# A change to a kernel

A Trainium2 kernel in raw Bass. Each change is traced through the code before it is run; then its result is given, and at the end why.

## The inputs

The reference program's inputs, by name, type and shape:

~~~text
x: float32 [16, 128, 256]
ctx_2048: float32 [16, 128, 256]
L0_attn_wq: float32 [256, 256]
L0_attn_wk: float32 [256, 256]
L0_attn_wv: float32 [256, 256]
L0_attn_wo: float32 [256, 256]
L0_attn_inv_freq: float32 [8]
L0_xattn_time_decay: float32 [256]
L0_xattn_time_first: float32 [256]
L0_ffn_w1: float32 [704, 256]
L0_ffn_w2: float32 [704, 256]
L0_ffn_w3: float32 [256, 704]
~~~

## The kernel

This version passes the check below. Parts that the changes do not touch are left out, as marked.

~~~python
from contextlib import ExitStack
import concourse.bass as bass
from concourse import mybir
ALU = mybir.AluOpType
ACT = mybir.ActivationFunctionType
AX = mybir.AxisListType
F32 = mybir.dt.float32
BF16 = mybir.dt.bfloat16
P = 128
TILES = 16
C = 256
HALVES = C // P
HEADS = 16
HD = C // HEADS
HH = HD // 2
PAD = 32
QUADS = P // PAD
BT = 4
BLK = BT * HEADS
MASK_ROWS = HD + BT
HIDDEN = 704
FH = HIDDEN // 2
FCH = 6
TP1 = P + 1
EPS = 1e-5
FLOOR = 1e-5
QMAX = 127.0
MAGIC = 12582912.0
NEG_BIG = -1e30
NEG_INIT = -1e38
SCALE = 1.0 / HD ** 0.5
TWO_PI_A = 6.28125
TWO_PI_B = 0.0019350051879882812
TWO_PI_C = 3.019916050561733e-07
INV_TWO_PI = 0.15915494309189535
PI_BELOW = 3.1415925
DEPTH = 4
LOOP_FROM, LOOP_TO = DEPTH + 2, TILES
STEPS = TILES + DEPTH
class Tile:
    def __init__(self, j, c):
        self.t = 2 * j + c
        self.pair = j + c // 2
        self.slot = c % 2
def wait(eng, sem, count):
    if isinstance(count, int) and count <= 0:
        return
    eng.wait_ge(sem, count)
def carry(eng, sem, count):
    eng.wait_ge(sem, count)
def run_steps(eng, step, ahead=0):
    def straight(s):
        step(lambda d: Tile(0, s - d) if 0 <= s - d < TILES else None)
    for s in range(LOOP_FROM):
        straight(s)
    loop_to = LOOP_TO - 2 * ahead
    with eng.Fori(LOOP_FROM // 2, loop_to // 2) as j:
        for u in range(2):
            step(lambda d: Tile(j, u - d))
    for s in range(loop_to, STEPS):
        straight(s)
def on(tile, stage, *which):
    if tile is not None:
        stage(tile, *which)
class Due:
    def __init__(self):
        self.begun = set()
    def __call__(self, what, tile):
        if tile is None or what in self.begun:
            return False
        self.begun.add(what)
        return True
def decoder_layer(nc, x_in, xT_in, ctxT_in, wqkv_in, wo_in, w1_in, w2_in, w3_in,
                  freq_in, decay_in, first_in, ident_in, pads_in, pos_in, out):
    with ExitStack() as ctx:
        def sb(name, shape, dt=F32):
            return ctx.enter_context(nc.sbuf_tensor(name, shape, dt))
        def ps(name, shape):
            return ctx.enter_context(nc.psum_tensor(name, shape, F32))
        def sem(name):
            return ctx.enter_context(nc.semaphore(name))
# ... lines 82 to 102 left out
        cos_t = sb("cos_t", [P, HH])
        sin_half = sb("sin_half", [P, HH])
        decay = sb("decay", [P, HALVES])
        neg_w = sb("neg_w", [P, HALVES])
        u_bias = sb("u_bias", [P, HALVES])
        w_tab = sb("w_tab", [P, HALVES, TP1])
        eps = sb("eps", [P, 1])
        minus_half = sb("minus_half", [P, 1])
        magic = sb("magic", [P, 1])
# ... lines 112 to 114 left out
        ctxT = [sb(f"ctxT{i}", [P, HALVES, P]) for i in range(2)]
# ... lines 116 to 137 left out
        x1 = [sb(f"x1_{i}", [P, C]) for i in range(2)]
        x2 = [sb(f"x2_{i}", [P, C]) for i in range(2)]
        y_out = sb("y_out", [P, C])
        k_t = sb("k_t", [P, HALVES, TP1])
        pp = sb("pp", [P, HALVES, TP1])
        k_wu = sb("k_wu", [P, 2, HALVES, P])
        gap = sb("gap", [P, 2, HALVES, P])
        gap_cut = sb("gap_cut", [P, 2, 2, HALVES, P])
        ex = sb("ex", [P, 2, 2, HALVES, TP1])
        e1b, e2b = (ex[:, i, 0, :, :] for i in range(2))
        e1, e2 = (ex[:, i, 1, :, 1:TP1] for i in range(2))
        e2v = sb("e2v", [P, HALVES, TP1])
        aa = sb("aa", [P, HALVES, TP1])
        bb = sb("bb", [P, HALVES, TP1])
        num1 = sb("num1", [P, HALVES, P])
        num2 = sb("num2", [P, HALVES, P])
        num = sb("num", [P, HALVES, P])
        den1 = sb("den1", [P, HALVES, P])
        den = sb("den", [P, HALVES, P])
        den_rec = sb("den_rec", [P, HALVES, P])
        yT = sb("yT", [P, HALVES, P])
        amax_x = sb("amax_x", [P, 1])
# ... lines 160 to 184 left out
        ps_kT = ps_yT = ps_w[:, 0:C]
# ... lines 186 to 191 left out
        ld_wkv = sem("ld_wkv")
# ... lines 193 to 197 left out
        consts = sem("consts")
# ... lines 199 to 201 left out
        sines = sem("sines")
        rope_ready = sem("rope_ready")
        decay_exp = sem("decay_exp")
        tables = sem("tables")
        w_sums = sem("w_sums")
        w_total = sem("w_total")
        w_scales = sem("w_scales")
# ... lines 209 to 244 left out
        out_ready = sem("out_ready")
        ln_done = [x1_ready, x2_ready, out_ready]
        k_turned = sem("k_turned")
        k_ready = sem("k_ready")
        k_wu_ready = sem("k_wu_ready")
        pp_done = sem("pp_done")
        gap_done = sem("gap_done")
        cut = [sem(f"cut{i}") for i in range(2)]
        wkv_exped = [sem(f"wkv_exped{i}") for i in range(2)]
        e2v_ready = sem("e2v_ready")
        aa_done = sem("aa_done")
        bb_done = sem("bb_done")
        num1_done = sem("num1_done")
        num2_done = sem("num2_done")
        den1_done = sem("den1_done")
        den_done = sem("den_done")
        den_recips = sem("den_recips")
        num_done = sem("num_done")
        y_ready = sem("y_ready")
        y_turned = sem("y_turned")
        amax_x_done = sem("amax_x_done")
# ... lines 266 to 286 left out
        down_done = sem("down_done")
        weight_pairs = [(w12_raw[:, :, 0, :], w12[:, :, 0, :]), (w12_raw[:, :, 1, :], w12[:, :, 1, :]),
                        (w3_raw[:], w3[:])]
        N_CONST = 10
        block = ctx.enter_context(nc.Block())
        @block.sync
        def _(sp):
            def load_xT(k):
                wait(sp, v_projected, k.t - 1)
                sp.dma_start(xT[k.slot][:], xT_in[bass.ds(k.t, 1)].rearrange("o p h n -> (o p) h n")
                             ).then_inc(ld_xT[k.slot], 16)
            def load_ctx(k):
                wait(sp, e2v_ready, k.t - 1)
                wait(sp, num2_done, k.t - 1)
                sp.dma_start(ctxT[k.slot][:], ctxT_in[bass.ds(k.t, 1)].rearrange("o p h n -> (o p) h n")
                             ).then_inc(ld_ctx[k.slot], 16)
            def load_x(k):
                wait(sp, res_done[0], k.t - 1)
                sp.dma_start(x_res[k.slot][:], x_in[bass.ds(k.t, 1)].rearrange("o p c -> (o p) c")
                             ).then_inc(ld_x[k.slot], 16)
            def store(k):
                wait(sp, out_ready, k.t + 1)
                sp.dma_start(out[bass.ds(k.t, 1)].rearrange("o p c -> (o p) c"), y_out[:]
                             ).then_inc(stored, 16)
            load_xT(Tile(0, 0))
            for h in range(HALVES):
                sp.dma_start(wqkv[:, h, :], wqkv_in[h * P:(h + 1) * P, :]).then_inc(ld_wqkv[h], 16)
            sp.dma_start(ident[:], ident_in).then_inc(ld_masks, 16)
            sp.dma_start(wo[:], wo_in.rearrange("(h p) n -> p h n", p=P)).then_inc(ld_wo, 16)
            def load_ffn_weights():
                for i, w in enumerate((w1_in, w2_in)):
                    sp.dma_start(w12_raw[:, :, i, :], w.rearrange("(h p) n -> p h n", p=P)).then_inc(ld_ffn, 16)
                full = HIDDEN // P
                sp.wait_ge(w3_cleared, 1)
                sp.dma_start(w3_raw[:, 0:full, :],
                             w3_in[0:full * P, :].rearrange("(k p) n -> p k n", p=P)).then_inc(ld_ffn, 16)
                sp.dma_start(w3_raw[0:HIDDEN - full * P, full, :], w3_in[full * P:HIDDEN, :]).then_inc(ld_ffn, 16)
            due = Due()
            def step(at):
                if due("FFN weights", at(1)):
                    load_ffn_weights()
                on(at(-1), load_xT)
                on(at(1), load_ctx)
                on(at(1), load_x)
                on(at(4), store)
            run_steps(sp, step, 1)
            sp.wait_ge(stored, 16 * TILES)
# ... lines 334 to 336 left out
            def turn(dst, src, **kw):
                return mm(dst, src, ident[:], start=True, stop=True, is_transpose=True, **kw)
# ... lines 339 to 346 left out
            def project_v(k):
                wait(pe, v_blocks, k.t)
                for h in range(HALVES):
                    last = mm(ps_v, xT[k.slot][:, h, :], wqkv[:, h, 2 * C:3 * C], start=h == 0, stop=h == 1)
                last.then_inc(v_projected, 1)
            def block_v(k):
                wait(pe, v_dmajor, k.t + 1)
                for jj in range(4):
                    last = turn(ps_vt[:, jj * P:(jj + 1) * P], vD[:, jj * P:(jj + 1) * P])
                last.then_inc(v_blocked, 1)
# ... lines 357 to 405 left out
            def turn_attn(k):
                wait(pe, attn_ready, k.t + 1)
                for h in range(HALVES):
                    last = turn(ps_aT[:, h * P:(h + 1) * P], attn[:, h * P:(h + 1) * P])
                last.then_inc(attn_turned, 1)
            def project_out(k):
                wait(pe, attnT_ready, k.t + 1)
                for h in range(HALVES):
                    last = mm(ps_wo, attnT[:, h, :], wo[:, h, :], start=h == 0, stop=h == 1)
                last.then_inc(wo_done, 1)
# ... lines 416 to 421 left out
            def turn_y(k):
                wait(pe, y_ready, k.t + 1)
                for h in range(HALVES):
                    last = turn(ps_yT[:, h * P:(h + 1) * P], yT[:, h, :])
                last.then_inc(y_turned, 1)
# ... lines 427 to 450 left out
            def down(k):
                wait(pe, hqT_ready, k.t + 1)
                for c in range(FCH):
                    last = mm(ps_b[:, 0:C], hqT[:, c, :], w3[:, c, :], start=c == 0, stop=c == FCH - 1)
                last.then_inc(down_done, 1)
            def sum_weights():
                pe.wait_ge(w_sums, 3)
                mm(ps_a[:, 0:3], ones[:], wsum[:], start=True, stop=True).then_inc(w_total, 1)
            due = Due()
            def step(at):
                on(at(0), project_qk)
                if due("constants", at(0)):
                    for ready, count in ((ld_masks, 32), (consts, N_CONST), (dve_consts, 3), (ld_wo, 16)):
                        pe.wait_ge(ready, count)
                on(at(2), turn_k)
                on(at(1), shift)
                on(at(4), turn_hq)
                on(at(0), project_v)
                on(at(4), down)
                on(at(1), weigh_v, 0)
                on(at(3), turn_xq)
                on(at(1), weigh_v, 1)
                if due("ternary weights", at(3)):
                    pe.wait_ge(ffn_ready, 1)
                on(at(3), up, 0)
                on(at(0), score)
                if due("weight sums", at(0)):
                    sum_weights()
                on(at(1), turn_attn)
                on(at(3), up, 1)
                on(at(1), project_out)
                on(at(0), block_v)
                on(at(2), turn_y)
            run_steps(pe, step)
        @block.scalar
        def _(act):
# ... lines 487 to 489 left out
            act.dma_start(pads[:], pads_in).then_inc(ld_masks, 16)
            act.dma_start(decay[:], decay_in).then_inc(ld_wkv, 16)
            act.dma_start(u_bias[:], first_in).then_inc(ld_wkv, 16)
            act.wait_ge(angle, 7)
            fn(sin_t[:], ang[:], ACT.Sin).then_inc(sines, 1)
            fn(sin_half[:], ang[:], ACT.Sin, scale=0.5).then_inc(sines, 1)
            act.wait_ge(ld_wkv, 32)
            fn(neg_w[:], decay[:], ACT.Exp).then_inc(decay_exp, 1)
            def copy_v(k):
                wait(act, v_projected, k.t + 1)
                wait(act, v_dmajor, k.t)
                fn(v_pad[:, :, 0:HD], ps_v.rearrange("p (h d) -> p h d", d=HD), ACT.Copy).then_inc(v_copied, 1)
            def copy_v_blocks(k):
                wait(act, v_blocked, k.t + 1)
                wait(act, heads_out, k.t - 1)
                fn(v_blk[k.slot][:], ps_vt[:].rearrange("p (j g d) -> p j g d", j=4, g=QUADS),
                   ACT.Copy).then_inc(v_blocks, 1)
            def exp_scores(k, bank):
                wait(act, shifted, 2 * k.t + 1 + bank)
                wait(act, heads_out, k.t)
                fn(probs[:, bank, :], ps_s[:, bank, :], ACT.Exp, scale=SCALE).then_inc(exped[bank], 1)
            def copy_attn(k):
                wait(act, attn_turned, k.t + 1)
                wait(act, wo_done, k.t)
                fn(attnT[:], ps_aT.rearrange("p (h n) -> p h n", h=HALVES),
                   ACT.Copy).then_inc(attnT_ready, 1)
            def copy_k(k):
                wait(act, k_turned, k.t + 1)
                wait(act, pp_done, k.t)
                fn(k_t[:, :, 1:TP1], ps_kT.rearrange("p (h n) -> p h n", h=HALVES), ACT.Copy).then_inc(k_ready, 1)
            def copy_k_wu(k):
                wait(act, k_turned, k.t + 1)
                wait(act, gap_done, k.t)
                for kind, tab in enumerate((neg_w, u_bias)):
                    for h in range(HALVES):
                        last = fn(k_wu[:, kind, h, :], ps_kT[:, h * P:(h + 1) * P], ACT.Identity,
                                  bias=tab[:, h:h + 1])
                last.then_inc(k_wu_ready, 1)
            def exp_gaps(k, i):
                wait(act, cut[i], k.t + 1)
                if i == 0:
                    wait(act, bb_done, k.t)
                    wait(act, den1_done, k.t)
                    wait(act, num1_done, k.t)
                else:
                    wait(act, e2v_ready, k.t)
                    wait(act, den_done, k.t)
                    wait(act, num2_done, k.t)
                fn(ex[:, i, :, :, 1:TP1].rearrange("p w h n -> p (w h) n"),
                   gap_cut[:, i].rearrange("p w h n -> p (w h) n"), ACT.Exp, scale=1.0 - 2.0 * i
                   ).then_inc(wkv_exped[i], 1)
            def scale_x(k):
                wait(act, s_x_ready, k.t + 1)
                wait(act, xq_turned, k.t)
                fn(xq32[:], x2[k.slot][:], ACT.Identity, bias=magic[:], scale=s_x[:]).then_inc(x_scaled, 1)
            def copy_xq(k):
                wait(act, xq_turned, k.t + 1)
                wait(act, up_done, 2 * k.t)
                fn(xqT[:], ps_a[:, 0:C].rearrange("p (h n) -> p h n", h=HALVES), ACT.Identity,
                   bias=neg_magic[:]).then_inc(xqT_ready, 1)
# ... lines 550 to 555 left out
            def copy_up(k, half):
                wait(act, up_done, 2 * k.t + 1 + half)
                wait(act, hid_done, 2 * k.t + half - 1)
                fn(up_s[half][:], ps_b[:, 0:FH], ACT.Copy).then_inc(up_copied, 1)
# ... lines 560 to 573 left out
            def round_weights():
                act.wait_ge(w_scales, 2)
                for i, (raw, dst) in enumerate(weight_pairs):
                    fn(raw, raw, ACT.Identity, bias=magic[:], scale=wrec[:, i:i + 1]).then_inc(w_rounded, 1)
            def scale_h(k):
                wait(act, s_h_ready, k.t + 1)
                wait(act, hq_turned, k.t)
                fn(hq32[:, 0:HIDDEN], hid[:], ACT.Identity, bias=magic[:], scale=s_h[:]).then_inc(h_scaled, 1)
            def copy_hq(k):
# ... lines 583 to 585 left out
                fn(hqT[:, 4:6, :], ps_b[:, C:2 * C].rearrange("p (c n) -> p c n", n=P), ACT.Identity,
                   bias=neg_magic[:]).then_inc(hqT_ready, 1)
            act.wait_ge(consts, N_CONST)
            act.wait_ge(decay_exp, 1)
            act.wait_ge(dve_consts, 3)
            due = Due()
            def step(at):
                on(at(2), layernorm, 0)
                on(at(4), scale_h)
                on(at(2), copy_k_wu)
                on(at(2), copy_k)
                on(at(3), layernorm, 1)
                if due("rounding", at(1)):
                    round_weights()
                on(at(1), exp_scores, 0)
                on(at(4), copy_hq)
                on(at(1), exp_scores, 1)
                on(at(0), copy_v)
                on(at(3), scale_x)
                on(at(2), exp_gaps, 0)
                on(at(3), copy_xq)
                on(at(2), exp_gaps, 1)
                on(at(3), tanh_gate, 0)
                on(at(3), copy_up, 0)
                on(at(1), copy_attn)
                on(at(3), tanh_gate, 1)
                on(at(3), copy_up, 1)
                on(at(0), copy_v_blocks)
                on(at(4), layernorm, 2)
            run_steps(act, step)
        @block.gpsimd
        def _(pool):
            g = nc.gpsimd
            g.memset(hq32[:, HIDDEN:FCH * P], MAGIC).then_inc(consts, 1)
            g.memset(k_t[:, :, 0:1], NEG_INIT).then_inc(consts, 1)
            g.memset(ex[:].rearrange("p i w h n -> p (i w h) n")[:, :, 0:1], 0.0).then_inc(consts, 1)
            g.memset(e2v[:, :, 0:1], 0.0).then_inc(consts, 1)
            g.memset(eps[:], EPS).then_inc(consts, 1)
            g.memset(minus_half[:], -0.5).then_inc(consts, 1)
            g.memset(ones[:], 1.0).then_inc(consts, 1)
            pool.wait_ge(ld_masks, 32)
            g.tensor_copy(qk_rot[:, 0:HEADS, HD:PAD], pads[:, 0:1, :].broadcast_to([P, HEADS, HD])).then_inc(consts, 1)
            g.tensor_copy(qk_rot[:, HEADS:, HD:PAD], pads[:, 1:2, :].broadcast_to([P, HEADS, HD])).then_inc(consts, 1)
            g.tensor_copy(v_pad[:, :, HD:PAD], pads[:, 2:3, :].broadcast_to([P, HEADS, HD])).then_inc(consts, 1)
            pool.wait_ge(consts, N_CONST)
            def rotate(k):
                wait(pool, rope_products, k.t + 1)
                wait(pool, qk_dmajor, k.t)
                g.tensor_tensor(qk_rot[:, :, 0:HH], qk_cos[:, :, 0, :], qk_sin[:, :, 1, :], ALU.subtract)
                g.tensor_tensor(qk_rot[:, :, HH:HD], qk_sin[:, :, 0, :], qk_cos[:, :, 1, :],
                                ALU.add).then_inc(rotated, 1)
            def gaps(k):
                wait(pool, pp_done, k.t + 1)
                wait(pool, k_wu_ready, k.t + 1)
                for i in range(2):
                    wait(pool, cut[i], k.t)
                g.tensor_tensor(gap[:], pp[:, :, 0:P].unsqueeze(1).broadcast_to([P, 2, HALVES, P]), k_wu[:],
                                ALU.subtract).then_inc(gap_done, 1)
            def weigh_ctx(k):
                wait(pool, wkv_exped[1], k.t + 1)
                wait(pool, ld_ctx[k.slot], 16 * (k.pair + 1))
                wait(pool, aa_done, k.t)
                g.tensor_tensor(e2v[:, :, 1:TP1], e2b[:, :, 1:TP1], ctxT[k.slot][:],
                                ALU.mult).then_inc(e2v_ready, 1)
            def numerator_ctx(k):
                wait(pool, wkv_exped[1], k.t + 1)
                wait(pool, num_done, k.t)
                wait(pool, ld_ctx[k.slot], 16 * (k.pair + 1))
                g.tensor_tensor(num2[:], e2, ctxT[k.slot][:], ALU.mult).then_inc(num2_done, 1)
            def denominator(k):
                wait(pool, den1_done, k.t + 1)
                wait(pool, den_recips, k.t)
                g.tensor_tensor(den[:], e2, den1[:], ALU.add).then_inc(den_done, 1)
            def add_num(k):
                wait(pool, num1_done, k.t + 1)
                wait(pool, num2_done, k.t + 1)
                wait(pool, y_ready, k.t)
                g.tensor_tensor(num[:], num1[:], num2[:], ALU.add).then_inc(num_done, 1)
            def divide(k):
                wait(pool, num_done, k.t + 1)
                wait(pool, den_recips, k.t + 1)
                wait(pool, y_turned, k.t)
                g.tensor_tensor(yT[:], num[:], den_rec[:], ALU.mult).then_inc(y_ready, 1)
            def inv_std(k, i):
                wait(pool, mv_done[i], k.t + 1)
                g.tensor_tensor(var_eps[i][:], mv[i][:, 1:2], eps[:], ALU.add).then_inc(eps_added[i], 1)
                wait(pool, eps_added[i], k.t + 1)
                wait(pool, ln_done[i], k.t)
                g.tensor_tensor(rstd[i][:], var_eps[i][:], minus_half[:], ALU.pow).then_inc(rstd_done[i], 1)
                carry(pool, consts, N_CONST)
                wait(pool, rstd_done[i], k.t + 1)
                g.tensor_scalar(nmr[i][:], mv[i][:, 0:1], rstd[i][:], -1.0, ALU.mult, ALU.mult
                                ).then_inc(nmr_done[i], 1)
# ... lines 679 to 694 left out
            def ternary_weights():
                for i, (raw, dst) in enumerate(weight_pairs):
                    pool.wait_ge(w_cut, i + 1)
                    last = g.tensor_scalar(dst, raw, -MAGIC, 1.0, ALU.add, ALU.mult)
                last.then_inc(ffn_ready, 1)
            due = Due()
            def step(at):
                on(at(0), rotate)
                on(at(2), gaps)
                if due("weight scales", at(3)):
                    pool.wait_ge(w_scales, 5)
                on(at(3), ffn_scales)
                on(at(2), weigh_ctx)
                on(at(2), numerator_ctx)
                on(at(2), denominator)
                on(at(3), hidden, 0)
                on(at(2), add_num)
                on(at(4), inv_std, 2)
                on(at(2), divide)
                on(at(3), hidden, 1)
                if due("ternary weights", at(1)):
                    ternary_weights()
                on(at(1), inv_std, 0)
                on(at(2), inv_std, 1)
            run_steps(pool, step)
        @block.vector
        def _(dve):
# ... lines 722 to 734 left out
            dve.wait_ge(angle, 6)
            v.tensor_scalar(ang[:], ang[:], PI_BELOW, -PI_BELOW, ALU.min, ALU.max).then_inc(angle, 1)
            dve.wait_ge(sines, 2)
            v.tensor_tensor(cos_t[:], sin_half[:], sin_half[:], ALU.mult).then_inc(rope_ready, 1)
            dve.wait_ge(rope_ready, 1)
            v.tensor_scalar(cos_t[:], cos_t[:], -2.0, 1.0, ALU.mult, ALU.add).then_inc(rope_ready, 1)
            dve.wait_ge(rope_ready, 2)
            dve.wait_ge(ld_masks, 32)
            v.tensor_scalar(neg_eye[:].rearrange("p a b -> p (a b)"), ident[:], -1.0, None,
                            ALU.mult).then_inc(dve_consts, 1)
            groups = 4 * HEADS
            def rope(k):
# ... lines 747 to 753 left out
            def to_dmajor(k):
                wait(dve, rotated, k.t + 1)
                wait(dve, scores, k.t - 1)
                v.transpose(qkD[k.slot][:].rearrange("p q (t h) -> p q h t", h=HEADS),
                            qk_rot[:].rearrange("p (q h) d -> p q h d", q=2)).then_inc(qk_dmajor, 1)
            def v_to_dmajor(k):
                wait(dve, v_copied, k.t + 1)
                wait(dve, v_blocked, k.t)
                v.transpose(vD[:].rearrange("p (t h) -> p h t", h=HEADS), v_pad[:]).then_inc(v_dmajor, 1)
# ... lines 763 to 768 left out
            def max_rows(k):
                wait(dve, quad_maxed, k.t + 1)
                wait(dve, lo_ready, k.t)
                v.tensor_reduce(row_max[:], quad_max[:], AX.X, ALU.max).then_inc(maxed, 1)
            def max_hi_part(k):
                wait(dve, maxed, k.t + 1)
                wait(dve, shifted, 2 * k.t)
                v.tensor_copy(max_hi[:], row_max[:]).then_inc(hi_ready, 1)
            def max_lo_part(k):
                wait(dve, hi_ready, k.t + 1)
                v.tensor_tensor(max_lo[:], row_max[:], max_hi[:], ALU.subtract).then_inc(lo_ready, 1)
            def heads_to_tokens(k):
                wait(dve, heads_out, k.t + 1)
                wait(dve, attn_ready, k.t)
                v.transpose(o_tok[:], ps_o[:].rearrange("p (t h) -> p h t", h=HEADS)
                            ).then_inc(o_tokens, 1)
            def recip_sums(k):
                wait(dve, o_tokens, k.t + 1)
                v.reciprocal(o_rec[:], o_tok[:, :, HD]).then_inc(o_recips, 1)
# ... lines 788 to 806 left out
            def moments(k, i):
                wait(dve, res_done[i], k.t + 1)
                v.bn_stats(stats[i][:], res[i][:]).then_inc(stats_done[i], 1)
# ... lines 810 to 812 left out
                wait(dve, nmr_done[i], k.t)
                v.bn_aggr(mv[i][:], stats[i][:]).then_inc(mv_done[i], 1)
            def flat(t):
                return t[:].rearrange("p h n -> p (h n)")
            def scan_pp(k):
                wait(dve, k_ready, k.t + 1)
                wait(dve, gap_done, k.t)
                v.tensor_tensor_scan(flat(pp), flat(w_tab), flat(k_t), NEG_INIT, ALU.add, ALU.max
                                     ).then_inc(pp_done, 1)
            def cut_gap(k, i):
                wait(dve, gap_done, k.t + 1)
                wait(dve, wkv_exped[i], k.t)
                if i == 0:
                    v.tensor_scalar(gap_cut[:, 0], gap[:], 0.0, NEG_INIT, ALU.min, ALU.max).then_inc(cut[0], 1)
                else:
                    v.tensor_scalar(gap_cut[:, 1], gap[:], 0.0, -NEG_INIT, ALU.max, ALU.min).then_inc(cut[1], 1)
            def scan_bb(k):
                for i in range(2):
                    wait(dve, wkv_exped[i], k.t + 1)
                wait(dve, den1_done, k.t)
                v.tensor_tensor_scan(flat(bb), e1b.rearrange("p h n -> p (h n)"),
                                     e2b.rearrange("p h n -> p (h n)"), 0.0,
                                     ALU.mult, ALU.add).then_inc(bb_done, 1)
            def scan_aa(k):
                wait(dve, e2v_ready, k.t + 1)
                wait(dve, num1_done, k.t)
                v.tensor_tensor_scan(flat(aa), e1b.rearrange("p h n -> p (h n)"), flat(e2v), 0.0,
                                     ALU.mult, ALU.add).then_inc(aa_done, 1)
            def numerator_state(k):
                wait(dve, aa_done, k.t + 1)
                wait(dve, num_done, k.t)
                v.tensor_tensor(num1[:], e1, aa[:, :, 0:P], ALU.mult).then_inc(num1_done, 1)
            def denominator_part(k):
                wait(dve, bb_done, k.t + 1)
                wait(dve, den_done, k.t)
                v.tensor_tensor(den1[:], e1, bb[:, :, 0:P], ALU.mult).then_inc(den1_done, 1)
            def recip_den(k):
                wait(dve, den_done, k.t + 1)
                wait(dve, y_ready, k.t)
                v.reciprocal(den_rec[:], den[:]).then_inc(den_recips, 1)
            def amax_of_x(k):
                wait(dve, x2_ready, k.t + 1)
                wait(dve, c_x_done, k.t)
                v.tensor_reduce(amax_x[:], x2[k.slot][:], AX.X, ALU.max, apply_absolute_value=True
                                ).then_inc(amax_x_done, 1)
# ... lines 858 to 862 left out
            def recip_x(k):
                wait(dve, c_x_done, k.t + 1)
                wait(dve, x_scaled, k.t)
                v.reciprocal(s_x[:], c_x[:]).then_inc(s_x_ready, 1)
# ... lines 867 to 881 left out
            def recip_h(k):
                wait(dve, c_h_done, k.t + 1)
                wait(dve, s_h_ready, k.t)
                v.reciprocal(rec_h[:], c_h[:]).then_inc(rec_h_done, 1)
            def scale_of_h(k):
                wait(dve, rec_h_done, k.t + 1)
                wait(dve, h_scaled, k.t)
                v.tensor_scalar(s_h[:], rec_h[:], s_h0[:], QMAX, ALU.mult, ALU.mult).then_inc(s_h_ready, 1)
            def scale_of_out(k):
                wait(dve, c_h_done, k.t + 1)
                wait(dve, res_done[2], k.t)
                v.tensor_scalar(s_out[:], c_h[:], k_down[:], None, ALU.mult).then_inc(s_out_ready, 1)
            def wkv_tables():
                dve.wait_ge(decay_exp, 1)
                v.memset(w_tab[:, :, 0:1], NEG_INIT).then_inc(tables, 1)
                v.tensor_scalar(w_tab[:, :, 1:TP1], neg_w[:].unsqueeze(2).broadcast_to([P, HALVES, P]), -1.0,
                                None, ALU.mult).then_inc(tables, 1)
                dve.wait_ge(tables, 2)
            def weight_sums():
                dve.wait_ge(ld_ffn, 64)
                dve.wait_ge(consts, N_CONST)
                for i, (raw, dst) in enumerate(weight_pairs):
                    v.tensor_reduce(wsum[:, i:i + 1], raw, AX.XY, ALU.add, apply_absolute_value=True
                                    ).then_inc(w_sums, 1)
            def cut_weights(i):
                raw, dst = weight_pairs[i]
                dve.wait_ge(w_rounded, i + 1)
                v.tensor_scalar(raw, raw, MAGIC + 1.0, MAGIC - 1.0, ALU.min, ALU.max).then_inc(w_cut, 1)
            def weight_scales():
                dve.wait_ge(w_total, 1)
                v.tensor_scalar(wmean[:], ps_a[:, 0:3], 1.0 / (HIDDEN * C), FLOOR, ALU.mult, ALU.max
                                ).then_inc(w_scales, 1)
                dve.wait_ge(w_scales, 1)
                v.reciprocal(wrec[:], wmean[:]).then_inc(w_scales, 1)
                for dst, i, s in ((k_gate, 0, 0.5), (k_up, 1, 1.0), (k_down, 2, 1.0 / QMAX)):
                    v.tensor_scalar(dst[:], wmean[:, i:i + 1], s, None, ALU.mult).then_inc(w_scales, 1)
            due = Due()
            def step(at):
                if due("weight sums", at(1)):
                    weight_sums()
                    wkv_tables()
                on(at(2), normalise)
                on(at(3), numerator_state)
                on(at(3), recip_den)
                if due("weight scales", at(1)):
                    weight_scales()
                if due("last cut", at(2)):
                    cut_weights(2)
                on(at(1), max_quads)
                on(at(4), gate_up, 1)
                on(at(2), residual, 0)
                on(at(2), moments, 0)
                on(at(1), max_rows)
                on(at(2), mean_var, 0)
                on(at(4), amax_of_h)
                on(at(4), floor_h)
                on(at(3), residual, 1)
                on(at(4), recip_h)
                on(at(1), max_hi_part)
                on(at(4), scale_of_h)
                on(at(3), moments, 1)
                on(at(1), max_lo_part)
                on(at(4), scale_of_out)
                on(at(3), mean_var, 1)
                on(at(0), rope)
                on(at(2), scan_pp)
                on(at(3), amax_of_x)
                on(at(3), floor_x)
                on(at(3), recip_x)
                if due("first cuts", at(1)):
                    cut_weights(0)
                    cut_weights(1)
                on(at(0), to_dmajor)
                on(at(2), cut_gap, 0)
                on(at(4), residual, 2)
                on(at(2), cut_gap, 1)
                on(at(0), v_to_dmajor)
                on(at(4), moments, 2)
                on(at(1), heads_to_tokens)
                on(at(2), scan_bb)
                on(at(1), recip_sums)
                on(at(2), denominator_part)
                on(at(4), mean_var, 2)
                on(at(3), gate_up, 0)
                on(at(2), scan_aa)
            run_steps(dve, step)
_OUT = (TILES, P, C)
def kernel(x, ctx_2048, L0_attn_wq, L0_attn_wk, L0_attn_wv, L0_attn_wo, L0_attn_inv_freq,
           L0_xattn_time_decay, L0_xattn_time_first, L0_ffn_w1, L0_ffn_w2, L0_ffn_w3):
    import numpy as np
    import concourse.bacc as bacc
    from concourse.bass_utils import run_bass_kernel_spmd
    x = np.asarray(x)
    def channels_first(a):
        return np.asarray(a).reshape(TILES, P, HALVES, P).transpose(0, 3, 2, 1)
    def evens_first(w):
        return np.asarray(w).reshape(HEADS, HH, 2, C).transpose(0, 2, 1, 3).reshape(C, C)
    def by_half(p):
        return np.asarray(p).reshape(HALVES, P).T
    token = np.arange(P) % BT
    pads = np.zeros((P, 3, HD), np.float32)
    for r in range(BT):
        pads[:, 0, r] = token == r
        pads[:, 1, r] = np.where(token == r, 0.0, NEG_BIG)
    pads[:, 2, 0] = 1.0
    arrays = {
        "x_in": x,
        "xT_in": channels_first(x),
        "ctxT_in": channels_first(ctx_2048),
        "wqkv_in": np.concatenate([evens_first(L0_attn_wq), evens_first(L0_attn_wk),
                                   np.asarray(L0_attn_wv)], axis=0).T,
        "wo_in": np.asarray(L0_attn_wo).T,
        "w1_in": np.asarray(L0_ffn_w1).T,
        "w2_in": np.asarray(L0_ffn_w2).T,
        "w3_in": np.asarray(L0_ffn_w3).T,
        "freq_in": np.broadcast_to(np.asarray(L0_attn_inv_freq), (P, HH)),
        "decay_in": by_half(L0_xattn_time_decay),
        "first_in": by_half(L0_xattn_time_first),
        "ident_in": np.eye(P, dtype=np.float32),
        "pads_in": pads,
        "pos_in": np.arange(P, dtype=np.float32).reshape(P, 1),
    }
    nc = bacc.Bacc("TRN2", target_bir_lowering=False, num_devices=1)
    args = []
    for name in arrays:
        arrays[name] = np.ascontiguousarray(arrays[name])
        args.append(nc.dram_tensor(name, arrays[name].shape, mybir.dt.from_np(arrays[name].dtype),
                                   kind="ExternalInput").ap())
    args.append(nc.dram_tensor("out", _OUT, F32, kind="ExternalOutput").ap())
    decoder_layer(nc, *args)
    r = run_bass_kernel_spmd(nc, [arrays], core_ids=[0])
    return r.results[0]["out"]
~~~

## The check

Each version is built for the chip and then run in the instruction-level simulator with its race detector on. The run must end, and the outputs must be finite and agree with the reference within bounds. A version can fail by a data race, a semaphore race, a deadlock, NaN or inf, wrong values, a read of memory that it has not written, or a refusal by the build. The simulator fills memory that was never written with NaN and refuses most reads of bytes that still belong to an earlier tile. The race detector takes semaphore waits and drains, with what follows from them, as order. Queue order serves between TensorE's matmuls and transposes, except in the row-tile case below; on another engine it does not order a compute instruction's write after an earlier compute instruction's read, whatever the distance. It also counts as data races, when nothing orders them, two engines on one PSUM bank and 32-partition quadrant, reads included; two matmuls from different row tiles of one tiling mode into one bank and quadrant; and two Pool instructions in which different Q7 cores both read or both write the same 16 partitions, the cores being counted from each operand's start partition. A wait on an engine's compute instruction covers its earlier compute instructions. Most reads of SBUF or PSUM bytes last written under another tensor's name are refused, padding included.

## Change 1, to the kernel above

~~~diff
--- before.py
+++ after.py
@@ -27,7 +27,7 @@
 QMAX = 127.0
 MAGIC = 12582912.0
 NEG_BIG = -1e30
-NEG_INIT = -1e38
+U_CUT = 60.0
 SCALE = 1.0 / HD ** 0.5
 TWO_PI_A = 6.28125
 TWO_PI_B = 0.0019350051879882812
@@ -103,9 +103,12 @@
         cos_t = sb("cos_t", [P, HH])
         sin_half = sb("sin_half", [P, HH])
         decay = sb("decay", [P, HALVES])
-        neg_w = sb("neg_w", [P, HALVES])
+        rate = sb("rate", [P, HALVES])
+        w_step = sb("w_step", [P, HALVES])
+        u_past = sb("u_past", [P, HALVES])
+        u_now = sb("u_now", [P, HALVES])
         u_bias = sb("u_bias", [P, HALVES])
-        w_tab = sb("w_tab", [P, HALVES, TP1])
+        w_tab = sb("w_tab", [P, 2, HALVES, TP1])
         eps = sb("eps", [P, 1])
         minus_half = sb("minus_half", [P, 1])
         magic = sb("magic", [P, 1])
@@ -138,22 +141,10 @@
         x1 = [sb(f"x1_{i}", [P, C]) for i in range(2)]
         x2 = [sb(f"x2_{i}", [P, C]) for i in range(2)]
         y_out = sb("y_out", [P, C])
-        k_t = sb("k_t", [P, HALVES, TP1])
-        pp = sb("pp", [P, HALVES, TP1])
-        k_wu = sb("k_wu", [P, 2, HALVES, P])
-        gap = sb("gap", [P, 2, HALVES, P])
-        gap_cut = sb("gap_cut", [P, 2, 2, HALVES, P])
-        ex = sb("ex", [P, 2, 2, HALVES, TP1])
-        e1b, e2b = (ex[:, i, 0, :, :] for i in range(2))
-        e1, e2 = (ex[:, i, 1, :, 1:TP1] for i in range(2))
-        e2v = sb("e2v", [P, HALVES, TP1])
-        aa = sb("aa", [P, HALVES, TP1])
-        bb = sb("bb", [P, HALVES, TP1])
-        num1 = sb("num1", [P, HALVES, P])
-        num2 = sb("num2", [P, HALVES, P])
-        num = sb("num", [P, HALVES, P])
-        den1 = sb("den1", [P, HALVES, P])
-        den = sb("den", [P, HALVES, P])
+        past = sb("past", [P, 2, HALVES, TP1])
+        now = sb("now", [P, 2, HALVES, P])
+        state = sb("state", [P, 2, HALVES, TP1])
+        frac = sb("frac", [P, 2, HALVES, P])
         den_rec = sb("den_rec", [P, HALVES, P])
         yT = sb("yT", [P, HALVES, P])
         amax_x = sb("amax_x", [P, 1])
@@ -202,6 +193,7 @@
         sines = sem("sines")
         rope_ready = sem("rope_ready")
         decay_exp = sem("decay_exp")
+        u_cuts = sem("u_cuts")
         tables = sem("tables")
         w_sums = sem("w_sums")
         w_total = sem("w_total")
@@ -245,21 +237,12 @@
         out_ready = sem("out_ready")
         ln_done = [x1_ready, x2_ready, out_ready]
         k_turned = sem("k_turned")
-        k_ready = sem("k_ready")
-        k_wu_ready = sem("k_wu_ready")
-        pp_done = sem("pp_done")
-        gap_done = sem("gap_done")
-        cut = [sem(f"cut{i}") for i in range(2)]
-        wkv_exped = [sem(f"wkv_exped{i}") for i in range(2)]
-        e2v_ready = sem("e2v_ready")
-        aa_done = sem("aa_done")
-        bb_done = sem("bb_done")
-        num1_done = sem("num1_done")
-        num2_done = sem("num2_done")
-        den1_done = sem("den1_done")
-        den_done = sem("den_done")
+        k_exped = sem("k_exped")
+        ctx_past = sem("ctx_past")
+        ctx_now = sem("ctx_now")
+        scanned = sem("scanned")
+        frac_done = sem("frac_done")
         den_recips = sem("den_recips")
-        num_done = sem("num_done")
         y_ready = sem("y_ready")
         y_turned = sem("y_turned")
         amax_x_done = sem("amax_x_done")
@@ -287,7 +270,7 @@
         down_done = sem("down_done")
         weight_pairs = [(w12_raw[:, :, 0, :], w12[:, :, 0, :]), (w12_raw[:, :, 1, :], w12[:, :, 1, :]),
                         (w3_raw[:], w3[:])]
-        N_CONST = 10
+        N_CONST = 9
         block = ctx.enter_context(nc.Block())
         @block.sync
         def _(sp):
@@ -296,8 +279,8 @@
                 sp.dma_start(xT[k.slot][:], xT_in[bass.ds(k.t, 1)].rearrange("o p h n -> (o p) h n")
                              ).then_inc(ld_xT[k.slot], 16)
             def load_ctx(k):
-                wait(sp, e2v_ready, k.t - 1)
-                wait(sp, num2_done, k.t - 1)
+                wait(sp, ctx_past, k.t - 1)
+                wait(sp, ctx_now, k.t - 1)
                 sp.dma_start(ctxT[k.slot][:], ctxT_in[bass.ds(k.t, 1)].rearrange("o p h n -> (o p) h n")
                              ).then_inc(ld_ctx[k.slot], 16)
             def load_x(k):
@@ -494,7 +477,9 @@
             fn(sin_t[:], ang[:], ACT.Sin).then_inc(sines, 1)
             fn(sin_half[:], ang[:], ACT.Sin, scale=0.5).then_inc(sines, 1)
             act.wait_ge(ld_wkv, 32)
-            fn(neg_w[:], decay[:], ACT.Exp).then_inc(decay_exp, 1)
+            fn(rate[:], decay[:], ACT.Exp).then_inc(decay_exp, 1)
+            act.wait_ge(decay_exp, 1)
+            fn(w_step[:], rate[:], ACT.Exp, scale=-1.0).then_inc(decay_exp, 1)
             def copy_v(k):
                 wait(act, v_projected, k.t + 1)
                 wait(act, v_dmajor, k.t)
@@ -513,31 +498,15 @@
                 wait(act, wo_done, k.t)
                 fn(attnT[:], ps_aT.rearrange("p (h n) -> p h n", h=HALVES),
                    ACT.Copy).then_inc(attnT_ready, 1)
-            def copy_k(k):
+            def exp_k(k):
                 wait(act, k_turned, k.t + 1)
-                wait(act, pp_done, k.t)
-                fn(k_t[:, :, 1:TP1], ps_kT.rearrange("p (h n) -> p h n", h=HALVES), ACT.Copy).then_inc(k_ready, 1)
-            def copy_k_wu(k):
-                wait(act, k_turned, k.t + 1)
-                wait(act, gap_done, k.t)
-                for kind, tab in enumerate((neg_w, u_bias)):
+                wait(act, scanned, k.t)
+                wait(act, frac_done, k.t)
+                wait(act, ctx_now, k.t)
+                for dst, tab in ((past[:, 0, :, 1:TP1], u_past), (now[:, 0], u_now)):
                     for h in range(HALVES):
-                        last = fn(k_wu[:, kind, h, :], ps_kT[:, h * P:(h + 1) * P], ACT.Identity,
-                                  bias=tab[:, h:h + 1])
-                last.then_inc(k_wu_ready, 1)
-            def exp_gaps(k, i):
-                wait(act, cut[i], k.t + 1)
-                if i == 0:
-                    wait(act, bb_done, k.t)
-                    wait(act, den1_done, k.t)
-                    wait(act, num1_done, k.t)
-                else:
-                    wait(act, e2v_ready, k.t)
-                    wait(act, den_done, k.t)
-                    wait(act, num2_done, k.t)
-                fn(ex[:, i, :, :, 1:TP1].rearrange("p w h n -> p (w h) n"),
-                   gap_cut[:, i].rearrange("p w h n -> p (w h) n"), ACT.Exp, scale=1.0 - 2.0 * i
-                   ).then_inc(wkv_exped[i], 1)
+                        last = fn(dst[:, h, :], ps_kT[:, h * P:(h + 1) * P], ACT.Exp, bias=tab[:, h:h + 1])
+                last.then_inc(k_exped, 1)
             def scale_x(k):
                 wait(act, s_x_ready, k.t + 1)
                 wait(act, xq_turned, k.t)
@@ -586,14 +555,13 @@
                 fn(hqT[:, 4:6, :], ps_b[:, C:2 * C].rearrange("p (c n) -> p c n", n=P), ACT.Identity,
                    bias=neg_magic[:]).then_inc(hqT_ready, 1)
             act.wait_ge(consts, N_CONST)
-            act.wait_ge(decay_exp, 1)
+            act.wait_ge(u_cuts, 3)
             act.wait_ge(dve_consts, 3)
             due = Due()
             def step(at):
                 on(at(2), layernorm, 0)
                 on(at(4), scale_h)
-                on(at(2), copy_k_wu)
-                on(at(2), copy_k)
+                on(at(2), exp_k)
                 on(at(3), layernorm, 1)
                 if due("rounding", at(1)):
                     round_weights()
@@ -602,9 +570,7 @@
                 on(at(1), exp_scores, 1)
                 on(at(0), copy_v)
                 on(at(3), scale_x)
-                on(at(2), exp_gaps, 0)
                 on(at(3), copy_xq)
-                on(at(2), exp_gaps, 1)
                 on(at(3), tanh_gate, 0)
                 on(at(3), copy_up, 0)
                 on(at(1), copy_attn)
@@ -617,9 +583,8 @@
         def _(pool):
             g = nc.gpsimd
             g.memset(hq32[:, HIDDEN:FCH * P], MAGIC).then_inc(consts, 1)
-            g.memset(k_t[:, :, 0:1], NEG_INIT).then_inc(consts, 1)
-            g.memset(ex[:].rearrange("p i w h n -> p (i w h) n")[:, :, 0:1], 0.0).then_inc(consts, 1)
-            g.memset(e2v[:, :, 0:1], 0.0).then_inc(consts, 1)
+            g.memset(past[:].rearrange("p i h n -> p (i h) n")[:, :, 0:1], 0.0).then_inc(consts, 1)
+            g.memset(w_tab[:].rearrange("p i h n -> p (i h) n")[:, :, 0:1], 0.0).then_inc(consts, 1)
             g.memset(eps[:], EPS).then_inc(consts, 1)
             g.memset(minus_half[:], -0.5).then_inc(consts, 1)
             g.memset(ones[:], 1.0).then_inc(consts, 1)
@@ -634,38 +599,30 @@
                 g.tensor_tensor(qk_rot[:, :, 0:HH], qk_cos[:, :, 0, :], qk_sin[:, :, 1, :], ALU.subtract)
                 g.tensor_tensor(qk_rot[:, :, HH:HD], qk_sin[:, :, 0, :], qk_cos[:, :, 1, :],
                                 ALU.add).then_inc(rotated, 1)
-            def gaps(k):
-                wait(pool, pp_done, k.t + 1)
-                wait(pool, k_wu_ready, k.t + 1)
-                for i in range(2):
-                    wait(pool, cut[i], k.t)
-                g.tensor_tensor(gap[:], pp[:, :, 0:P].unsqueeze(1).broadcast_to([P, 2, HALVES, P]), k_wu[:],
-                                ALU.subtract).then_inc(gap_done, 1)
-            def weigh_ctx(k):
-                wait(pool, wkv_exped[1], k.t + 1)
+            def weigh_past(k):
+                wait(pool, k_exped, k.t + 1)
                 wait(pool, ld_ctx[k.slot], 16 * (k.pair + 1))
-                wait(pool, aa_done, k.t)
-                g.tensor_tensor(e2v[:, :, 1:TP1], e2b[:, :, 1:TP1], ctxT[k.slot][:],
-                                ALU.mult).then_inc(e2v_ready, 1)
-            def numerator_ctx(k):
-                wait(pool, wkv_exped[1], k.t + 1)
-                wait(pool, num_done, k.t)
+                wait(pool, scanned, k.t)
+                g.tensor_tensor(past[:, 1, :, 1:TP1], past[:, 0, :, 1:TP1], ctxT[k.slot][:],
+                                ALU.mult).then_inc(ctx_past, 1)
+            def weigh_now(k):
+                wait(pool, k_exped, k.t + 1)
                 wait(pool, ld_ctx[k.slot], 16 * (k.pair + 1))
-                g.tensor_tensor(num2[:], e2, ctxT[k.slot][:], ALU.mult).then_inc(num2_done, 1)
-            def denominator(k):
-                wait(pool, den1_done, k.t + 1)
+                wait(pool, frac_done, k.t)
+                g.tensor_tensor(now[:, 1], now[:, 0], ctxT[k.slot][:], ALU.mult).then_inc(ctx_now, 1)
+            def add_now(k):
+                wait(pool, scanned, k.t + 1)
+                wait(pool, ctx_now, k.t + 1)
                 wait(pool, den_recips, k.t)
-                g.tensor_tensor(den[:], e2, den1[:], ALU.add).then_inc(den_done, 1)
-            def add_num(k):
-                wait(pool, num1_done, k.t + 1)
-                wait(pool, num2_done, k.t + 1)
                 wait(pool, y_ready, k.t)
-                g.tensor_tensor(num[:], num1[:], num2[:], ALU.add).then_inc(num_done, 1)
+                g.tensor_tensor(frac[:].rearrange("p i h n -> p (i h) n"),
+                                state[:].rearrange("p i h n -> p (i h) n")[:, :, 0:P],
+                                now[:].rearrange("p i h n -> p (i h) n"), ALU.add).then_inc(frac_done, 1)
             def divide(k):
-                wait(pool, num_done, k.t + 1)
+                wait(pool, frac_done, k.t + 1)
                 wait(pool, den_recips, k.t + 1)
                 wait(pool, y_turned, k.t)
-                g.tensor_tensor(yT[:], num[:], den_rec[:], ALU.mult).then_inc(y_ready, 1)
+                g.tensor_tensor(yT[:], frac[:, 1], den_rec[:], ALU.mult).then_inc(y_ready, 1)
             def inv_std(k, i):
                 wait(pool, mv_done[i], k.t + 1)
                 g.tensor_tensor(var_eps[i][:], mv[i][:, 1:2], eps[:], ALU.add).then_inc(eps_added[i], 1)
@@ -700,17 +657,13 @@
             due = Due()
             def step(at):
                 on(at(0), rotate)
-                on(at(2), gaps)
+                on(at(3), add_now)
                 if due("weight scales", at(3)):
                     pool.wait_ge(w_scales, 5)
+                on(at(3), divide)
                 on(at(3), ffn_scales)
-                on(at(2), weigh_ctx)
-                on(at(2), numerator_ctx)
-                on(at(2), denominator)
                 on(at(3), hidden, 0)
-                on(at(2), add_num)
                 on(at(4), inv_std, 2)
-                on(at(2), divide)
                 on(at(3), hidden, 1)
                 if due("ternary weights", at(1)):
                     ternary_weights()
@@ -739,6 +692,11 @@
             dve.wait_ge(rope_ready, 1)
             v.tensor_scalar(cos_t[:], cos_t[:], -2.0, 1.0, ALU.mult, ALU.add).then_inc(rope_ready, 1)
             dve.wait_ge(rope_ready, 2)
+            dve.wait_ge(ld_wkv, 32)
+            v.tensor_scalar(u_now[:], u_bias[:], 0.0, -U_CUT, ALU.min, ALU.max).then_inc(u_cuts, 1)
+            v.tensor_scalar(u_past[:], u_bias[:], -1.0, 0.0, ALU.mult, ALU.min).then_inc(u_cuts, 1)
+            dve.wait_ge(u_cuts, 2)
+            v.tensor_scalar(u_past[:], u_past[:], -U_CUT, None, ALU.max).then_inc(u_cuts, 1)
             dve.wait_ge(ld_masks, 32)
             v.tensor_scalar(neg_eye[:].rearrange("p a b -> p (a b)"), ident[:], -1.0, None,
                             ALU.mult).then_inc(dve_consts, 1)
@@ -813,43 +771,16 @@
                 wait(dve, nmr_done[i], k.t)
                 v.bn_aggr(mv[i][:], stats[i][:]).then_inc(mv_done[i], 1)
             def flat(t):
-                return t[:].rearrange("p h n -> p (h n)")
-            def scan_pp(k):
-                wait(dve, k_ready, k.t + 1)
-                wait(dve, gap_done, k.t)
-                v.tensor_tensor_scan(flat(pp), flat(w_tab), flat(k_t), NEG_INIT, ALU.add, ALU.max
-                                     ).then_inc(pp_done, 1)
-            def cut_gap(k, i):
-                wait(dve, gap_done, k.t + 1)
-                wait(dve, wkv_exped[i], k.t)
-                if i == 0:
-                    v.tensor_scalar(gap_cut[:, 0], gap[:], 0.0, NEG_INIT, ALU.min, ALU.max).then_inc(cut[0], 1)
-                else:
-                    v.tensor_scalar(gap_cut[:, 1], gap[:], 0.0, -NEG_INIT, ALU.max, ALU.min).then_inc(cut[1], 1)
-            def scan_bb(k):
-                for i in range(2):
-                    wait(dve, wkv_exped[i], k.t + 1)
-                wait(dve, den1_done, k.t)
-                v.tensor_tensor_scan(flat(bb), e1b.rearrange("p h n -> p (h n)"),
-                                     e2b.rearrange("p h n -> p (h n)"), 0.0,
-                                     ALU.mult, ALU.add).then_inc(bb_done, 1)
-            def scan_aa(k):
-                wait(dve, e2v_ready, k.t + 1)
-                wait(dve, num1_done, k.t)
-                v.tensor_tensor_scan(flat(aa), e1b.rearrange("p h n -> p (h n)"), flat(e2v), 0.0,
-                                     ALU.mult, ALU.add).then_inc(aa_done, 1)
-            def numerator_state(k):
-                wait(dve, aa_done, k.t + 1)
-                wait(dve, num_done, k.t)
-                v.tensor_tensor(num1[:], e1, aa[:, :, 0:P], ALU.mult).then_inc(num1_done, 1)
-            def denominator_part(k):
-                wait(dve, bb_done, k.t + 1)
-                wait(dve, den_done, k.t)
-                v.tensor_tensor(den1[:], e1, bb[:, :, 0:P], ALU.mult).then_inc(den1_done, 1)
+                return t[:].rearrange("p i h n -> p (i h n)")
+            def scan(k):
+                wait(dve, ctx_past, k.t + 1)
+                wait(dve, frac_done, k.t)
+                v.tensor_tensor_scan(flat(state), flat(w_tab), flat(past), 0.0, ALU.mult, ALU.add
+                                     ).then_inc(scanned, 1)
             def recip_den(k):
-                wait(dve, den_done, k.t + 1)
+                wait(dve, frac_done, k.t + 1)
                 wait(dve, y_ready, k.t)
-                v.reciprocal(den_rec[:], den[:]).then_inc(den_recips, 1)
+                v.reciprocal(den_rec[:], frac[:, 0]).then_inc(den_recips, 1)
             def amax_of_x(k):
                 wait(dve, x2_ready, k.t + 1)
                 wait(dve, c_x_done, k.t)
@@ -892,10 +823,10 @@
                 wait(dve, res_done[2], k.t)
                 v.tensor_scalar(s_out[:], c_h[:], k_down[:], None, ALU.mult).then_inc(s_out_ready, 1)
             def wkv_tables():
-                dve.wait_ge(decay_exp, 1)
-                v.memset(w_tab[:, :, 0:1], NEG_INIT).then_inc(tables, 1)
-                v.tensor_scalar(w_tab[:, :, 1:TP1], neg_w[:].unsqueeze(2).broadcast_to([P, HALVES, P]), -1.0,
-                                None, ALU.mult).then_inc(tables, 1)
+                dve.wait_ge(decay_exp, 2)
+                for i in range(2):
+                    v.tensor_scalar(w_tab[:, i, :, 1:TP1], w_step[:].unsqueeze(2).broadcast_to([P, HALVES, P]), 1.0,
+                                    None, ALU.mult).then_inc(tables, 1)
                 dve.wait_ge(tables, 2)
             def weight_sums():
                 dve.wait_ge(ld_ffn, 64)
@@ -921,7 +852,6 @@
                     weight_sums()
                     wkv_tables()
                 on(at(2), normalise)
-                on(at(3), numerator_state)
                 on(at(3), recip_den)
                 if due("weight scales", at(1)):
                     weight_scales()
@@ -944,7 +874,6 @@
                 on(at(4), scale_of_out)
                 on(at(3), mean_var, 1)
                 on(at(0), rope)
-                on(at(2), scan_pp)
                 on(at(3), amax_of_x)
                 on(at(3), floor_x)
                 on(at(3), recip_x)
@@ -952,18 +881,14 @@
                     cut_weights(0)
                     cut_weights(1)
                 on(at(0), to_dmajor)
-                on(at(2), cut_gap, 0)
                 on(at(4), residual, 2)
-                on(at(2), cut_gap, 1)
                 on(at(0), v_to_dmajor)
                 on(at(4), moments, 2)
                 on(at(1), heads_to_tokens)
-                on(at(2), scan_bb)
+                on(at(2), scan)
                 on(at(1), recip_sums)
-                on(at(2), denominator_part)
                 on(at(4), mean_var, 2)
                 on(at(3), gate_up, 0)
-                on(at(2), scan_aa)
             run_steps(dve, step)
 _OUT = (TILES, P, C)
 def kernel(x, ctx_2048, L0_attn_wq, L0_attn_wk, L0_attn_wv, L0_attn_wo, L0_attn_inv_freq,
~~~

### Trace

1. Hunks in order.
 - `NEG_INIT` goes, `U_CUT` comes.
 - `neg_w` becomes `rate`, `w_step`, `u_past`, `u_now`; `w_tab` grows to [P, 2, HALVES, TP1].
 - `k_t`, `pp`, `k_wu`, `gap`, `gap_cut`, `ex`, `e2v`, `aa`, `bb`, the nums and dens go; `past`, `now`, `state`, `frac` come.
 - Semaphores: `u_cuts` is added; the old WKV set is replaced by `k_exped`, `ctx_past`, `ctx_now`, `scanned`, `frac_done`.
 - `N_CONST` is 9.
 - SP: `load_ctx` waits on `ctx_past` and `ctx_now`.
 - ACT: a second setup Exp, `exp_k` in place of `copy_k`, `copy_k_wu`, `exp_gaps`; wait on `u_cuts`.
 - Pool: two memsets; `weigh_past`, `weigh_now`, `add_now`, `divide`; step list.
 - DVE: `u_now`/`u_past` clamps, `scan`, `recip_den`, `wkv_tables`; step list.

2. Space. Per partition `past` and `state` take 2*2*129*4 = 2064 bytes each, `now` and `frac` 2048 each. `ex` alone took 2*2*2*129*4 = 4128 and `gap_cut` 4096. The footprint shrinks, even with `w_tab` up by 1032.

3. Constants count. Pool increments `consts` for `hq32`, `past`, `w_tab`, `eps`, `minus_half`, `ones`, and then three `tensor_copy` pads: 6 + 3 = 9, which equals `N_CONST = 9`. Every `wait_ge(consts, N_CONST)` can be met.

4. Setup on ACT. `fn(rate[:], decay[:], ACT.Exp)` raises `decay_exp` to 1, `act.wait_ge(decay_exp, 1)` orders the read of `rate`, and the second Exp raises it to 2. DVE `wkv_tables` waits for 2 before it reads `w_step`. The value is exp(-exp(decay)), the per-token decay.

5. Setup on DVE. Is there a cycle between `dve.wait_ge(ld_wkv, 32)` and ACT? ACT issues both DMAs before its `angle` wait, and DVE reaches 7 on `angle` before this point, so both counts arrive. `u_now` clamps u to [-60, 0]; `u_past` is min(-u, 0), then max with -60 after `dve.wait_ge(u_cuts, 2)`. The in-place rewrite is ordered, and ACT waits `u_cuts` 3 before any `exp_k`. If u > 0 the past carries exp(k-u) and the now carries exp(k); the ratio is kept.

6. Table columns. Column 0 of every `w_tab` row and of every `past` row is 0 from the Pool. At each row start the scan computes 0*state + 0 = 0, so one scan over four rows of 129 resets between halves and between denominator and numerator. DVE passes `dve.wait_ge(consts, N_CONST)` in `weight_sums` before `wkv_tables` and `scan`. The pad read is covered.

7. Operand legality. `exp_k` reads `ps_kT` from PSUM on ACT and writes fp32 SBUF with a [P, 1] bias, which is allowed. All Pool operands are SBUF. `state` viewed as "p (i h) n" cut to 0:P gives [P, 4, 128], equal to `now`.

8. Tile 0 on ACT, global step 2. `exp_k` waits `k_turned` 1; its `scanned`, `frac_done`, `ctx_now` counts are 0 and emit nothing. It writes `past[:, 0, :, 1:TP1]` and `now[:, 0]`, then `k_exped` becomes 1.

9. Who then raises `ctx_past`? The only increment is `ALU.mult).then_inc(ctx_past, 1)` inside `weigh_past`. `ctx_now` is raised only inside `weigh_now`. These are Python functions and emit nothing until called through `on(...)`.

10. The new Pool step, rebuilt from the hunk and the unchanged tail: `rotate` at(0), `add_now` at(3), the scales wait, `divide` at(3), `ffn_scales` at(3), `hidden` 0, `inv_std` 2 at(4), `hidden` 1, ternary weights, `inv_std` 0 at(1), `inv_std` 1 at(2), `run_steps`. The lines `on(at(2), weigh_ctx)` and `on(at(2), numerator_ctx)` are removed, and no line calls `weigh_past` or `weigh_now`. Could a call sit in an unshown part of the step? The hunk header gives 17 old and 13 new lines, which match the lines shown, and the next hunk starts at old 739, new 692, the same offset of 47 as after this one. Nothing was inserted between them, and ACT, DVE and SP steps do not name either function.

11. Consequence on DVE. At step 2 `on(at(2), scan)` for tile 0 executes `wait(dve, ctx_past, k.t + 1)`, that is `wait_ge(ctx_past, 1)`. The count stays 0 for ever, so `scanned` stays 0 and DVE goes no further than that instruction.

12. The others follow. Pool at step 3 would wait in `add_now` for `scanned` 1 and `ctx_now` 1. ACT at step 3 waits in `exp_k` of tile 1 for `scanned` 1. PE at step 2 waits in `turn_y` for `y_ready` 1, which comes only from `divide`. SP waits in `load_ctx` of tile 2 for `ctx_past` 1. No engine can free the rest.

13. A second question: would the stage shift work even with those calls? PE's `on(at(2), turn_y)` is unchanged, so `turn_y` of tile 0 closes PE step 2. `divide` of tile 0 now sits in Pool step 3, behind `rotate` of tile 3, which waits `rope_products` 4. `project_qk` of tile 3 is PE step 3, behind `turn_y`. The body of `rope` is left out; if it waits for that projection, as its data require, a further cycle exists. The verdict does not need it.

14. Could something fail before the stall? Tile 0 writes `past`, `now` and the tables into bytes nobody else has touched, and `exp_k` of tile 1 is held. The reuse of `ps_kT` by `turn_k` of tile 1 comes in PE step 3, after `turn_y` of tile 0, so it is never reached. The body of `turn_k` is left out and is not judged. No output leaves: `store` needs `out_ready`, which lies behind stalled stages, so no wrong value or NaN can be reported for an output. A read of unwritten `past[:, 1]` by the scan is also prevented, since the wait stands in front of it.

15. Weighing. The missing calls make `wait_ge(ctx_past, 1)` unsatisfiable on every schedule, at tile 0. The placement of `divide` against `turn_y` is a probable second cycle of the same class. The numerics and the setup ordering close. The forecast is a deadlock, met first at DVE's `scan` of tile 0.

Verdict before the run: it deadlocks (chance of passing: 2 in 100).

### Result

The version deadlocked.

~~~text
DeadlockException: Deadlock detected!
simulate(): machine quiescent with 32 timeline(s) still parked — deadlock:
  core 0 I-1844: parked on SemWait { wait: SyncWait { sync_type: semaphore, id: 153, ant_name: Some("attn_turned"), wait_mode: sem_ge_imm, wait_value: Some(2), wait_reg: None }, receive_overhead_ns: 4 }
  core 0 I-2357: parked on SemWait { wait: SyncWait { sync_type: semaphore, id: 162, ant_name: Some("mv_done0"), wait_mode: sem_ge_imm, wait_value: Some(2), wait_reg: None }, receive_overhead_ns: 35 }
  core 0 I-2908: parked on SemWait { wait: SyncWait { sync_type: semaphore, id: 179, ant_name: Some("ctx_past"), wait_mode: sem_ge_imm, wait_value: Some(1), wait_reg: None }, receive_overhead_ns: 7 }
  core 0 I-554: parked on SemWait { wait: SyncWait { sync_type: semaphore, id: 152, ant_name: Some("attn_ready"), wait_mode: sem_ge_imm, wait_value: Some(2), wait_reg: None }, receive_overhead_ns: 29 }
[cut]
~~~

## Trying a fix

Steps 9 to 11 found it: `ctx_past` waits for 1 in DVE's `scan`. Tile 1's `attn_ready`, `attn_turned` and `mv_done0` waits for 2 follow; the message is cut. Pool needs both weigh calls, and `divide` of a tile before its `inv_std` 1, as step 13's doubt suggests.

~~~diff
--- before.py
+++ after.py
@@ -658,11 +658,13 @@
             def step(at):
                 on(at(0), rotate)
-                on(at(3), add_now)
+                on(at(2), weigh_past)
+                on(at(2), weigh_now)
                 if due("weight scales", at(3)):
                     pool.wait_ge(w_scales, 5)
-                on(at(3), divide)
                 on(at(3), ffn_scales)
                 on(at(3), hidden, 0)
+                on(at(2), add_now)
                 on(at(4), inv_std, 2)
+                on(at(2), divide)
                 on(at(3), hidden, 1)
                 if due("ternary weights", at(1)):
~~~

`weigh_past` feeds `scan`, and `weigh_now` feeds `add_now`. With `add_now` and `divide` at stage 2, `divide` precedes `inv_std` 1 of its tile and again feeds the unchanged `turn_y`; its wait for `recip_den` in DVE's next step existed before the change. Counts and buffer reuse close for `past`, `now`, `state` and `frac`, and space is unchanged. The risk is a cycle through left-out bodies, or numerics never run so far; both seem small. Chance of passing: 88 in 100.

The patched version passed the check.

The pass confirms that emitted `weigh_past` and `weigh_now` end the stall and that this version's values hold in the check; the patched version was not run on a chip. The patch cures the fault but gives up stage 3 for `add_now` and `divide`, a move not tested alone. Its reason, "`divide` of a tile before its `inv_std` 1", guesses at the left-out `residual`; step 13 names `rotate` and `turn_y`, not `inv_std`.

## Why change 1 failed

The deciding rule comes from the code: a wait needs an emitted increment, and a stage function emits none until it is called. Before the change, `on(at(2), weigh_ctx)` and `on(at(2), numerator_ctx)` emitted the increments that the scan and the loads waited for. A chip would hang too. The Trainium skill, in Debugging Trainium Hangs, names unsatisfiable semaphore waits as a usual cause.

The trace in hindsight. Steps 9 to 11 decided it. Step 12 is false for three engines. "PE at step 2 waits in `turn_y`": it parks earlier in that step, in `turn_attn` of tile 1. "ACT at step 3 waits in `exp_k`": it parks in step 2, in `copy_attn` of tile 1. Pool "at step 3 would wait in `add_now`": it parks in step 2, in `inv_std` of tile 1. All three likely trace back to DVE's step 3, which holds `normalise` and `mean_var` of tile 1; the body of `normalise` and the first lines of `mean_var` are left out.

The second cycle in step 13, `divide` behind `rotate` of tile 3, rested on the unseen `rope` body, and no run tested it alone. The patched version lacks it, since `divide` of tile 0 stands in Pool step 2, ahead of that `rotate`. The first run left numerics untested; the pass covers them for the patched version.

To carry over. When a change replaces stage functions and rewrites an engine's step list, match every function that increments an awaited semaphore to a call in that list. Then find each engine's first blocked wait by walking its list in order.
